# A change to a kernel

A Trainium2 kernel in raw Bass. Each change is traced through the code before it is run; then its result is given, and at the end why.

## The inputs

From the reference program:

~~~python
kernel_name = 'mk_conv_seq_d1_conv_nhwc256_r2_4ada1e'
~~~

The reference program's inputs, by name, type and shape:

~~~text
x: float32 [16, 32, 32, 128]
L0_conv_ln_gamma: float32 [128]
L0_conv_ln_beta: float32 [128]
L0_conv_mlp_w1: float32 [32, 4]
L0_conv_mlp_b1: float32 [32]
L0_conv_mlp_w2: float32 [4, 32]
L0_conv_mlp_b2: float32 [4]
L0_conv_in_w: float32 [256, 128]
L0_conv_in_b: float32 [256]
L0_conv_gru_wih_f: float32 [384, 256]
L0_conv_gru_whh_f: float32 [384, 128]
L0_conv_gru_bih_f: float32 [384]
L0_conv_gru_bhh_f: float32 [384]
L0_conv_gru_wih_b: float32 [384, 256]
L0_conv_gru_whh_b: float32 [384, 128]
L0_conv_gru_bih_b: float32 [384]
L0_conv_gru_bhh_b: float32 [384]
L0_conv_out_w: float32 [128, 256]
L0_conv_out_b: float32 [128]
~~~

## The kernel

This version passes the check below. Parts that the changes do not touch are left out, as marked.

~~~python
from contextlib import ExitStack
import concourse.bass as bass
from concourse import mybir
P = 128
B, H, WD, C = 16, 32, 32, 128
L = H * WD
DI = 2 * C
HID = 128
TB = 8
NBLK = L // TB
RING = 2 * TB
COLS = 2 * B
TPP = L // P
EDGE = 2 * TB
EARLY = 16
SLOTS = 4
JA = 2
J_PE = 3
N_PE = 13
BIG = 1.5 * 2.0 ** 12
NORM_MIN = 2.0 ** 5
TOP = 2.0 ** 14
EPS = 1e-5
F32 = mybir.dt.float32
BF16 = mybir.dt.bfloat16
F16 = mybir.dt.float16
I32 = mybir.dt.int32
ALU = mybir.AluOpType
ACT = mybir.ActivationFunctionType
AX = mybir.AxisListType.X
G_R, G_Z, G_N, G_HN = range(4)
C_IDENT = 0
C_LEFT = C_IDENT + P
C_LEFT_EDGE = C_LEFT + P
C_RIGHT = C_LEFT_EDGE + P
C_RIGHT_EDGE = C_RIGHT + P
C_DIFF = C_RIGHT_EDGE + P
C_RESIZE = C_DIFF + P
C_WEIGHTS = C_RESIZE + P
C_POOL = C_WEIGHTS + 3 * TPP
C_IND = C_POOL + 3 * TPP * 4
C_END = C_IND + 2 * P
# ... lines 43 to 51 left out
        src = min(max((i + 0.5) * (H + 2) / H - 0.5, 0.0), H + 1)
# ... lines 53 to 94 left out
def build(nc, x, gamma, beta, w1t, b1, w2t, b2, in_w, in_b, wiht, whht, bih, bhh, outwt, out_b, consts, out):
    ctx = ExitStack()
    def sb(name, shape, dt=F32):
        return ctx.enter_context(nc.sbuf_tensor(name, shape, dt))
    def sem(name):
        return ctx.enter_context(nc.semaphore(name))
# ... lines 101 to 103 left out
    tiles = big[:, :].rearrange("p (k c) -> p k c", c=C)
    xin = sb("xin", [P, SLOTS, TPP, C])
    stats = sb("stats", [P, SLOTS, TPP, 6])
    moments = sb("moments", [P, SLOTS, TPP, 2])
    std = sb("std", [P, SLOTS, TPP])
    rstd = sb("rstd", [P, SLOTS, TPP])
    shift = sb("shift", [P, SLOTS, TPP])
    gamma_row = sb("gamma_row", [P, C])
    weighted = sb("weighted", [P, TPP, C])
    gray = sb("gray", [P, B, TPP + 2])
    beta_sum = sb("beta_sum", [P, 1])
    ones = sb("ones", [P, P])
    gb = sb("gb", [P, 2])
    eps = sb("eps", [P, 1])
    table = sb("table", [P, 1])
    con = sb("con", [P, C_END])
    ind = sb("ind", [6, 2 * P], BF16)
    inw = sb("inw", [P, DI // P, C])
    inb = sb("inb", [P, DI // P])
    wih = sb("wih", [P, 2, DI // P, 3 * HID])
    whh = sb("whh", [P, 2, 3 * HID])
    wsplit = sb("wsplit", [P, 3, 2, 3 * HID], F16)
    square = sb("square", [P, 2 * 3 * HID])
    sums = sb("sums", [P, 1])
    norm = sb("norm", [P, 2])
    scale = sb("scale", [P, 2])
    sk = sb("sk", [P, 2])
    usual = sb("usual", [1, 1], I32)
    wcomb = sb("wcomb", [P, 2, 3 * HID])
    outw = sb("outw", [P, 2, C])
    bfold = sb("bfold", [P, 2, 3])
    bih_col = sb("bih_col", [P, 2, 3])
# ... lines 136 to 158 left out
    below = sb("below", [P, 3, B])
    mask = sb("mask", [P, B], I32)
    state = sb("state", [P, 2, RING + 1, 3 * B])
    drive = sb("drive", [P, 2, 3 * COLS])
# ... lines 163 to 165 left out
    pair = [ctx.enter_context(nc.psum_tensor(f"bank{i}", [P, 1024], F32)) for i in range(4)]
    bank = [pair[i // 2][:, 512 * (i % 2):512 * (i % 2 + 1)] for i in range(8)]
    R, Z = bank[0:2], bank[2:4]
    NX = (bank[4:6], bank[6:8])
    Y = [R[q][:, 2 * P:4 * P] for q in range(2)]
    def candidate_of(q, e, d):
        return NX[q][d][:, 2 * P + 2 * B * e:2 * P + 2 * B * (e + 1)]
    w_in = sem("w_in")
    first_in = sem("first_in")
    x_in = [sem(f"x_in{q}") for q in range(SLOTS)]
    stats_set = sem("stats_set")
    moments_set = sem("moments_set")
    std_set = sem("std_set")
    rstd_set = sem("rstd_set")
    shift_set = sem("shift_set")
    xhat_act = sem("xhat_act")
    xhat_pool = sem("xhat_pool")
    gray_sum = sem("gray_sum")
    select_rest = sem("select_rest")
    fold_set = sem("fold_set")
    link_g = sem("link_g")
    xT_set = sem("xT_set")
    seq_set = sem("seq_set")
    w_mm = sem("w_mm")
    link_v = sem("link_v")
    bias_split = sem("bias_split")
# ... lines 192 to 198 left out
    gray_set = sem("gray_set")
# ... lines 200 to 206 left out
    terms_set = sem("terms_set")
    high_set = sem("high_set")
    weights_set = sem("weights_set")
    scores_mm = sem("scores_mm")
# ... lines 211 to 225 left out
    drive_ready = [sem(f"drive_ready{d}") for d in range(2)]
    square_set = sem("square_set")
    norm_mm = sem("norm_mm")
    norm_set = sem("norm_set")
    scale_set = sem("scale_set")
    y_ready = sem("y_ready")
    y_used = sem("y_used")
    tile_in0 = sem("tile_in0")
    tile_in1 = sem("tile_in1")
    out_done = sem("out_done")
    tile_in = (tile_in0, tile_in1)
    x_tok = x.rearrange("b h w c -> b (h w) c")
    out_tok = out.rearrange("b h w c -> b (h w) c")
    x_part = x_tok.rearrange("b (p j) c -> b p (j c)", j=TPP)
    N_PARAM = 16
    N_FIRST = 4
    def place(s, d):
        return s if d == 0 else TB - 1 - s
    def state_of(r, d):
        return state[:, d, r // TB * TB + place(r % TB, d), :].rearrange("p (n k) -> p n k", k=3)
    def thirds_of(t, e, d):
        return t[:, e, 3 * B * d:3 * B * (d + 1)].rearrange("p (n k) -> p n k", k=3)
    def tile_of(k):
        early = k if k < EARLY else k - (NBLK - 2 * EARLY)
        return xin[:, early // TPP, early % TPP, :] if min(k, NBLK - 1 - k) < EARLY else tiles[:, k, :]
    block = ctx.enter_context(nc.Block())
    @block.sync
    def _(sp):
        def load_image(n):
            if n >= SLOTS:
                sp.wait_ge(gray_sum, n + (1 - SLOTS))
                sp.wait_ge(xT_set, n + (1 - SLOTS))
            sp.dma_start(xin[:, n % SLOTS].rearrange("p j c -> p (j c)"), x_part[n]).then_inc(x_in[n % SLOTS], 16)
        load_image(0)
        load_image(1)
        for dst, src in ((con[:, 0:P], consts[:, 0:P]), (gb[:, 0:1], gamma), (gb[:, 1:2], beta),
                         (gamma_row[:, :], gamma.rearrange("c a -> a c").to_broadcast((P, C)))):
            sp.dma_start(dst, src).then_inc(first_in, 16)
        load_image(2)
        load_image(3)
        params = (
            (inw[:, :, :], in_w.rearrange("(k p) c -> p k c", p=P)),
            (inb[:, :], in_b),
            (wih[:, 0], wiht[0].rearrange("(k p) m -> p k m", p=P)),
            (wih[:, 1], wiht[1].rearrange("(k p) m -> p k m", p=P)),
            (whh[:, 0], whht[0]), (whh[:, 1], whht[1]),
            (outw[:, 0], outwt[0:HID]), (outw[:, 1], outwt[HID:2 * HID]),
            (mlp1[:, :], w1t), (mlpb1[:, :], b1), (mlp2[:, :], w2t),
            (mlpb2[:, :], b2.to_broadcast((P, 4))),
            (bih_col[:, :, :], bih), (bhh_col[:, :, :], bhh), (bias_col[:, 8:9], out_b),
            (con[:, P:C_END], consts[:, P:C_END]),
        )
        assert len(params) == N_PARAM
        for n in range(SLOTS, B):
            load_image(n)
            if n < 2 * SLOTS:
                for dst, src in params[(n - SLOTS) * 4:(n - SLOTS + 1) * 4]:
                    sp.dma_start(dst, src).then_inc(w_in, 16)
        sp.wait_ge(select_done, 1)
        def tile_rows(t, k):
            return t[:, k * TB:(k + 1) * TB, :].rearrange("b s c -> s b c")
        def load_tiles(k, q, wait):
            if wait is not None:
                sp.wait_ge(y_used, wait)
            for kk in (k, k * -1 + (NBLK - 1)):
                sp.dma_start(tile_of(kk), tile_rows(x_tok, kk)).then_inc(tile_in[q], 16)
        load_tiles(0, 0, None)
        load_tiles(1, 1, None)
        for i in range(1, NBLK // 4):
            for q in range(2):
                if i * 2 + q == EARLY:
                    sp.wait_ge(select_rest, 1)
                load_tiles(i * 2 + q, q, i * 4 + (2 * q - 2))
        for i in range(NBLK // 4, NBLK // 2):
            for q in range(2):
                for d in range(2):
                    k = i * 2 + q
                    kk = k if d == 0 else k * -1 + (NBLK - 1)
                    sp.wait_ge(y_used, i * 4 + (2 * q + d + 1))
                    sp.dma_start(tile_rows(out_tok, kk), tile_of(kk)).then_inc(out_done, 16)
        sp.wait_ge(out_done, 16 * NBLK)
    N_INIT = 12
    @block.gpsimd
    def _(g):
# ... lines 310 to 315 left out
            thirds = drive[:, e, :].rearrange("p (n k) -> p n k", k=3)
            g.memset(thirds[:, :, 1], 0.0).then_inc(init_done, 1)
            g.memset(thirds[:, :, 2], -BIG).then_inc(init_done, 1)
        g.memset(halves[:, :, :, :, :], 0.0).then_inc(init_done, 1)
        g.memset(state[:, :, RING, :], 0.0).then_inc(init_done, 1)
        def normalise(n):
            q = n % SLOTS
            g.wait_ge(shift_set, n + 1)
            for j in range(JA, TPP):
                ins = g.tensor_scalar(xin[:, q, j, :], xin[:, q, j, :], rstd[:, q, j:j + 1], shift[:, q, j:j + 1],
                                      ALU.mult, ALU.add)
            ins.then_inc(xhat_pool, 1)
        g.wait_ge(first_in, 16 * N_FIRST)
        for n in range(B):
            normalise(n)
        links = [0]
        def link(ins):
            links[0] += 1
            ins.then_inc(link_g, 1)
            g.wait_ge(link_g, links[0])
        g.wait_ge(w_in, 16 * N_PARAM)
        g.wait_ge(fold_set, 1)
        total = bias_col[:, 0:8].rearrange("p (g d) -> p d g", d=2)
        link(g.tensor_tensor(total[:, :, 0:3], bfold[:, :, :], bih_col[:, :, :], ALU.add))
        link(g.tensor_tensor(total[:, :, 0:2], total[:, :, 0:2], bhh_col[:, :, 0:2], ALU.add))
        link(g.tensor_copy(total[:, :, 3], bhh_col[:, :, 2]))
        g.wait_ge(scale_set, 1)
        link(g.tensor_scalar(bias_col[:, 0:8], bias_col[:, 0:8], sk[:, 0:1], None, ALU.mult))
        for k in range(3):
            link(g.tensor_copy(bias_bf[:, k, :], bias_col[:, :]))
            if k < 2:
                link(g.tensor_tensor(bias_col[:, :], bias_col[:, :], bias_bf[:, k, :], ALU.subtract))
        g.tensor_copy(bias_part[:, :].rearrange("p (n k) -> p k n", k=3), bias_bf[:, :, :]).then_inc(bias_split, 1)
        g.tensor_copy(ind[:, :], con[0:6, C_IND:C_IND + 2 * P]).then_inc(cast_set, 1)
    @block.scalar
    def _(act):
        def deviation(n):
            q = n % SLOTS
            act.wait_ge(moments_set, n + 1)
            act.activation(std[:, q, :], moments[:, q, :, 1], ACT.Sqrt, bias=eps[:, 0:1]).then_inc(std_set, 1)
        def normalise(n):
            q = n % SLOTS
            act.wait_ge(shift_set, n + 1)
            for j in range(JA):
                ins = act.activation(xin[:, q, j, :], xin[:, q, j, :], ACT.Identity,
                                     bias=shift[:, q, j:j + 1], scale=rstd[:, q, j:j + 1])
            ins.then_inc(xhat_act, 1)
        def evacuate_rows(n):
            act.wait_ge(xT_set, n + 1)
            act.activation(seq[:, n, :].rearrange("c (p j) -> c p j", j=TPP),
                           pair[n % 2][:, :].rearrange("c (j p) -> c p j", j=TPP),
                           ACT.Identity, bias=gb[:, 1:2], scale=gb[:, 0:1]).then_inc(seq_set, 1)
        def evacuate_columns(n):
            act.activation(seq_v[:, n, :].rearrange("c (m j h) -> c j m h", m=WD // TPP, j=TPP),
                           pair[n % 2][:, :].rearrange("c (j h m) -> c j m h", j=TPP, m=WD // TPP),
                           ACT.Identity, bias=gb[:, 1:2], scale=gb[:, 0:1]).then_inc(seq_set, 1)
        act.wait_ge(eps_set, 1)
        act.activation(table[:, :], eps[:, :], ACT.Sqrt)
        deviation(0)
        act.wait_ge(first_in, 16 * N_FIRST)
        for n in range(B):
            normalise(n)
            if n > 0:
                evacuate_rows(n - 1)
            if n < B - 1:
                deviation(n + 1)
            if n > 0:
                evacuate_columns(n - 1)
            if n == 10:
                act.wait_ge(w_in, 16 * N_PARAM)
                act.activation(square[:, :], whh[:, :, :].rearrange("p d n -> p (d n)"), ACT.Square,
                               accum_out=sums[:, 0:1]).then_inc(square_set, 1)
            if n == 13:
                act.wait_ge(norm_mm, 1)
                act.activation(norm[:, 0:1], bank[5][:, 4 * B:4 * B + 1], ACT.Sqrt).then_inc(norm_set, 1)
            if n == 14:
                act.wait_ge(w_mm, 1)
                for d in range(2):
                    ins = act.copy(bfold[:, d, :], bank[6 + d][:, 3 * HID:3 * HID + 3])
                ins.then_inc(fold_set, 1)
        evacuate_rows(B - 1)
        evacuate_columns(B - 1)
        act.wait_ge(scale_set, 1)
        w_all = whh[:, :, :].rearrange("p d n -> p (d n)")
        parts = [wsplit[:, k].rearrange("p d n -> p (d n)") for k in range(3)]
        act.activation(parts[0], w_all, ACT.Identity, scale=sk[:, 0:1]).then_inc(high_set, 1)
        act.activation(parts[2], w_all, ACT.Identity, scale=sk[:, 1:2]).then_inc(weights_set, 1)
        for d in range(2):
            act.activation(wcomb[:, d, :], bank[6 + d][:, 0:3 * HID], ACT.Identity,
                           scale=sk[:, 0:1]).then_inc(fold_set, 1)
        act.wait_ge(bias_mm, 1)
        act.copy(bias6[:, :], bank[0][0:6, :])
        act.copy(obias[:, :], bank[1][0:3, 0:C]).then_inc(bias_rows, 1)
        act.wait_ge(logits_set, 1)
        act.activation(lg[:, :, :], lg[:, :, :], ACT.Exp).then_inc(exp_set, 1)
        act.activation(table[:, :], eps[:, :], ACT.Sigmoid)
        act.wait_ge(init_done, N_INIT)
        def body(base, inverse, negative):
            for r in range(RING):
                q, s, e = r // TB, r % TB, r % 2
                turn = base + (r + 1)
                for d in range(2):
                    at = place(s, d) * COLS + d * B
                    act.wait_ge(reset_pre[d], turn)
                    act.activation(rpair[:, e, 2 * B * d:2 * B * (d + 1)].rearrange("p (n k) -> p n k", k=2)[:, :, 1],
                                   R[q][:, at:at + B], ACT.Sigmoid, scale=inverse).then_inc(reset_and_hn[d], 1)
                    act.wait_ge(update_pre[d], turn)
                    act.activation(thirds_of(gain, e, d)[:, :, 1],
                                   Z[q][:, at:at + B], ACT.Sigmoid, scale=negative).then_inc(update_ready[d], 1)
                    act.wait_ge(cand_pre[d], turn)
                    act.activation(thirds_of(drive, e, d)[:, :, 0],
                                   candidate_of(q, e, d).rearrange("p (n k) -> p n k", k=2)[:, :, 1],
                                   ACT.Tanh, scale=negative).then_inc(drive_ready[d], 1)
        def recurrence(inverse, negative):
            for i in range(L // RING):
                body(i * RING, inverse, negative)
        is_usual = act.value_load(usual[0:1, 0:1], min_val=0, max_val=1)
        with act.If(is_usual == 1):
            recurrence(NORM_MIN / TOP, -NORM_MIN / TOP)
        with act.Else():
            recurrence(scale[:, 0:1], scale[:, 1:2])
    @block.tensor
    def _(pe):
        identity = con[:, C_IDENT:C_IDENT + P]
        def one(out, w, m, start=True):
            return nc.tensor.matmul(out, w, m, start=start, stop=True, skip_group_check=True)
        def transposes(n):
            pe.wait_ge(xhat_pool, n + 1)
            pe.wait_ge(xhat_act, n + 1)
            if n >= 2:
                pe.wait_ge(seq_set, 2 * n - 2)
            for j in range(TPP):
                ins = nc.tensor.transpose(pair[n % 2][:, j * P:(j + 1) * P], xin[:, n % SLOTS, j, :], identity)
            ins.then_inc(xT_set, 1)
        def gray_columns(n):
            pe.wait_ge(seq_set, 2 * n + 1)
            tokens = seq[:, n, :].rearrange("c (p j) -> c p j", j=TPP)
            for j in range(TPP - J_PE, TPP):
                at = n * J_PE + j - (TPP - J_PE)
                ins = one(bank[4][:, at:at + 1], tokens[:, :, j], ones[:, 0:1])
            ins.then_inc(gray_mm, 1)
        def products(d, k):
            return nc.tensor.matmul(bank[6 + d][:, 0:3 * HID], inw[:, k, :], wih[:, d, k, :],
                                    start=(k == 0), stop=(k == DI // P - 1), skip_group_check=True)
        def folded(d, g):
            for k in range(DI // P):
                ins = nc.tensor.matmul(bank[6 + d][:, 3 * HID + g:3 * HID + g + 1],
                                       wih[:, d, k, g * HID:(g + 1) * HID], inb[:, k:k + 1],
                                       start=False, stop=(k == DI // P - 1), skip_group_check=True)
            return ins
        pe.wait_ge(first_in, 16 * N_FIRST)
        for n in range(B):
            transposes(n)
            if n == 1:
                pe.wait_ge(init_done, N_INIT)
                one(bank[5][:, 4 * B + 1:4 * B + 2], ones[:, :], gb[:, 1:2]).then_inc(beta_mm, 1)
            if 2 <= n < N_PE + 2:
                gray_columns(n - 2)
            if n == 8:
                pe.wait_ge(w_in, 16 * N_PARAM)
            if 8 <= n < 12:
                products((n - 8) // 2, n % 2)
            if n == 12:
                pe.wait_ge(square_set, 1)
                one(bank[5][:, 4 * B:4 * B + 1], ones[:, :], sums[:, :]).then_inc(norm_mm, 1)
                for g in range(3):
                    folded(0, g)
            if n == 13:
                for g in range(3):
                    ins = folded(1, g)
                ins.then_inc(w_mm, 1)
        def matrix(at):
            return con[:, at:at + P]
        halo = bank[5][:, 0:2 * B].rearrange("p (e b) -> p e b", e=2)
        across_v = bank[5][:, P:P + B * (TPP + 2)]
        across_h = bank[4][:, 2 * P:3 * P]
        pe.wait_ge(gray_sum, B)
        pe.wait_ge(gray_set, 1)
        one(halo[:, 0, :], matrix(C_LEFT), gray[:, :, TPP])
        one(halo[:, 0, :], matrix(C_LEFT_EDGE), gray[:, :, 2], start=False)
        one(halo[:, 1, :], matrix(C_RIGHT), gray[:, :, 1])
        one(halo[:, 1, :], matrix(C_RIGHT_EDGE), gray[:, :, TPP - 1], start=False).then_inc(halo_mm, 1)
        pe.wait_ge(halo_set, 1)
        one(across_v, matrix(C_DIFF), gray[:, :, :].rearrange("p b j -> p (b j)")).then_inc(diff_mm, 1)
        pe.wait_ge(horiz_set, 1)
        one(across_h, matrix(C_RESIZE), horiz.rearrange("p b j -> p (b j)")).then_inc(resize_mm, 1)
        def pooled(which, values, first=False):
            for j in range(TPP):
                at = C_POOL + (which * TPP + j) * 4
                ins = one(bank[2][0:4, 0:B], con[:, at:at + 4], values[:, :, j], start=first and j == 0)
            return ins
        pe.wait_ge(seq_set, 2 * B)
# ... lines 508 to 511 left out
        for g in range(4):
            nc.tensor.transpose(bank[0][0:6, g * HID:(g + 1) * HID], bias_part[:, 6 * g:6 * g + 6], identity)
        nc.tensor.transpose(bank[1][0:3, 0:C], bias_part[:, 24:27], identity).then_inc(bias_mm, 1)
        pe.wait_ge(gap_set, 1)
        pooled(2, turned_gap).then_inc(scores_mm, 1)
        pe.wait_ge(scores_set, 1)
        one(bank[3][0:32, 0:B], mlp1[:, :], scores[:, :]).then_inc(hid_mm, 1)
        pe.wait_ge(terms_set, 1)
        one(bank[3][:, P:P + 4 * B], ones[0:32, :], terms[:, :, :].rearrange("k c b -> k (c b)")).then_inc(logits_mm, 1)
        pe.wait_ge(fold_set, 3)
        def mm(o, w, m, start=False):
            return nc.tensor.matmul(o, w, m, start=start, stop=True, skip_group_check=True)
        def nx(q, d):
            return NX[q][d][:, 0:2 * P].rearrange("p (s b k) -> p s b k", s=TB, k=2)
        def gate(banks, q):
            return banks[q][:, 0:TB * COLS].rearrange("p (s d b) -> p s d b", s=TB, d=2)
        def fill_bias(q, which):
            bk = (R if which == G_R else Z)[q]
            return mm(bk[:, 0:2 * TB * B], bias6[:, which * HID:(which + 1) * HID], ind[:, :], start=True)
        def fill_bias_half(q, which, d):
            k = 0 if which == G_HN else 1
            return mm(nx(q, d)[:, :, :, k], bias6[:, which * HID:(which + 1) * HID],
                      ind[:, :].rearrange("p (s d b) -> p s d b", s=TB, d=2)[:, :, d, :],
                      start=(which == G_HN))
        def fill_input(q, kblk, g, d):
            kk = kblk if d == 0 else NBLK - 1 - kblk
            src = seq[:, :, kk * TB:(kk + 1) * TB].rearrange("c b s -> c s b")
            w = wcomb[:, d, g * HID:(g + 1) * HID]
            if g == G_N:
                return mm(nx(q, d)[:, :, :, 1], w, src)
            return mm(gate(R if g == G_R else Z, q)[:, :, d, :], w, src)
        FILL_BIAS = [(fill_bias, G_R), (fill_bias_half, G_HN, 0), (fill_bias, G_Z), (fill_bias_half, G_HN, 1),
                     None, (fill_bias_half, G_N, 0), (fill_bias_half, G_N, 1), None]
        FILL_INPUT = [None, None, (G_R, 0), (G_R, 1), (G_Z, 0), (G_Z, 1), (G_N, 0), (G_N, 1)]
        def project(q, d, start=False):
            h = state[:, d, q * TB:(q + 1) * TB, :].rearrange("p s (b k) -> p (s b) k", k=3)[:, :, 1]
            return mm(Y[q][:, d * C:(d + 1) * C], h, outw[:, d, :], start=start)
        def output_bias(q):
            return mm(Y[q][:, 0:C], ones3[:, :], obias[:, :])
        def step(base, r, d):
# ... lines 552 to 554 left out
            out_of = {G_R: gate(R, q)[:, at, d, :], G_Z: gate(Z, q)[:, at, d, :], G_N: nx(q, d)[:, at, :, 0]}
            def run(g, parts):
                for k, h in parts:
                    ins = mm(out_of[g], wsplit[:, k, d, g * HID:(g + 1) * HID], h)
                return ins
# ... lines 560 to 565 left out
            parts = ((0, high), (1, high), (2, low))
            run(G_R, parts).then_inc(reset_pre[d], 1)
            run(G_N, parts).then_inc(reset_and_hn[d], 1)
            if not alone:
                pe.wait_ge(update_ready[o], others)
            run(G_Z, parts).then_inc(update_pre[d], 1)
        def body(base, kblk, last=False):
            for r in range(RING):
# ... lines 574 to 592 left out
        pe.wait_ge(cast_set, 2)
        pe.wait_ge(weights_set, 2)
        pe.wait_ge(init_done, N_INIT)
        for g in (G_R, G_Z):
# ... lines 597 to 615 left out
    def _(dve):
        v = nc.vector
        links = [0]
        def link(ins):
            links[0] += 1
            ins.then_inc(link_v, 1)
            dve.wait_ge(link_v, links[0])
        v.memset(ones3[:, :], 1.0).then_inc(cast_set, 1)
        v.memset(eps[:, :], EPS).then_inc(eps_set, 1)
        def statistics(n):
            q = n % SLOTS
            dve.wait_ge(x_in[q], 16 * (n // SLOTS) + 16)
            for j in range(TPP):
                ins = v.bn_stats(out=stats[:, q, j, :], in_=xin[:, q, j, :])
            ins.then_inc(stats_set, 1)
            dve.wait_ge(stats_set, n + 1)
            for j in range(TPP):
                ins = v.bn_aggr(out=moments[:, q, j, :], in_=stats[:, q, j, :])
            ins.then_inc(moments_set, 1)
        def scales(n):
            q = n % SLOTS
            dve.wait_ge(std_set, n + 1)
            v.reciprocal(rstd[:, q, :], std[:, q, :]).then_inc(rstd_set, 1)
            dve.wait_ge(rstd_set, n + 1)
            dve.wait_ge(moments_set, n + 1)
            v.scalar_tensor_tensor(out=shift[:, q, :], in0=moments[:, q, :, 0], scalar=-1.0, in1=rstd[:, q, :],
                                   op0=ALU.mult, op1=ALU.mult).then_inc(shift_set, 1)
        def gray_sums(n):
            dve.wait_ge(xhat_act, n + 1)
            dve.wait_ge(xhat_pool, n + 1)
            if n > 0:
                dve.wait_ge(gray_sum, n)
            for j in range(TPP - J_PE if n < N_PE else TPP):
                ins = v.scalar_tensor_tensor(out=weighted[:, j, :], in0=xin[:, n % SLOTS, j, :], scalar=1.0, in1=gamma_row[:, :],
                                             op0=ALU.mult, op1=ALU.mult, accum_out=gray[:, n, 1 + j:2 + j])
            ins.then_inc(gray_sum, 1)
        statistics(0)
        scales(0)
        dve.wait_ge(first_in, 16 * N_FIRST)
        for n in range(B):
            if n < B - 1:
                statistics(n + 1)
            if n > 0:
                gray_sums(n - 1)
            if n < B - 1:
                scales(n + 1)
            if n == 4:
                dve.wait_ge(beta_mm, 1)
                v.tensor_copy(beta_sum[:, :], bank[5][:, 4 * B + 1:4 * B + 2]).then_inc(beta_set, 1)
        dve.wait_ge(gray_mm, N_PE)
        dve.wait_ge(beta_set, 1)
        v.tensor_scalar(gray[:, 0:N_PE, TPP - J_PE + 1:TPP + 1],
                        bank[4][:, 0:N_PE * J_PE].rearrange("p (b j) -> p b j", j=J_PE),
                        beta_sum[:, 0:1], None, ALU.subtract).then_inc(gray_set, 1)
        gray_sums(B - 1)
        def absolute(dst, src):
            return v.scalar_tensor_tensor(out=dst, in0=src, scalar=-1.0, in1=src, op0=ALU.mult, op1=ALU.max)
        dve.wait_ge(norm_set, 1)
        link(v.tensor_scalar(norm[:, 0:1], norm[:, 0:1], NORM_MIN, None, ALU.max))
        link(v.tensor_scalar(norm[:, 1:2].bitcast(I32), norm[:, 0:1].bitcast(I32), 0x7F800000, None, ALU.bitwise_and))
        v.tensor_scalar(scale[:, 0:1], norm[:, 1:2], 1.0 / TOP, None, ALU.mult)
        link(v.tensor_scalar(scale[:, 1:2], norm[:, 1:2], -1.0 / TOP, None, ALU.mult))
        v.reciprocal(sk[:, :], scale[:, :])
        v.tensor_scalar(usual[:, :], norm[0:1, 1:2], NORM_MIN, None, ALU.is_le).then_inc(scale_set, 1)
        dve.wait_ge(halo_mm, 1)
        v.tensor_copy(gray[:, :, 0::TPP + 1].rearrange("p b e -> p e b"),
                      bank[5][:, 0:2 * B].rearrange("p (e b) -> p e b", e=2)).then_inc(halo_set, 1)
        dve.wait_ge(halo_set, 1)
        link(v.tensor_tensor(across, gray[:, :, 2:TPP + 2], gray[:, :, 0:TPP], ALU.subtract))
        absolute(horiz, across).then_inc(horiz_set, 1)
        dve.wait_ge(diff_mm, 1)
        link(v.tensor_copy(vert[:, :, :], bank[5][:, P:P + B * (TPP + 2)].rearrange("p (b j) -> p b j", b=B)))
        absolute(vert, vert).then_inc(vert_set, 1)
        dve.wait_ge(vert_set, 1)
        for k in range(3):
            tap = con[:, C_WEIGHTS + k * TPP:C_WEIGHTS + (k + 1) * TPP].unsqueeze(1).to_broadcast([P, B, TPP])
            ins = v.tensor_tensor(taps[:, k], vert[:, :, k:k + TPP], tap, ALU.mult)
        link(ins)
        link(v.tensor_tensor(taps[:, 0], taps[:, 0], taps[:, 1], ALU.add))
        link(v.tensor_tensor(taps[:, 0], taps[:, 0], taps[:, 2], ALU.add))
        dve.wait_ge(resize_mm, 1)
        link(v.tensor_tensor(across, bank[4][:, 2 * P:3 * P].rearrange("p (b j) -> p b j", b=B), taps[:, 0], ALU.subtract))
        absolute(turned_gap, across).then_inc(gap_set, 1)
        dve.wait_ge(high_set, 1)
        v.scalar_tensor_tensor(out=wsplit[:, 1].rearrange("p d n -> p (d n)"), in0=whh[:, :, :].rearrange("p d n -> p (d n)"),
                               scalar=sk[:, 0:1], in1=wsplit[:, 0].rearrange("p d n -> p (d n)"),
                               op0=ALU.mult, op1=ALU.subtract).then_inc(weights_set, 1)
        dve.wait_ge(scores_mm, 1)
        v.tensor_copy(scores[:, :], bank[2][0:4, 0:B]).then_inc(scores_set, 1)
        dve.wait_ge(hid_mm, 1)
        link(v.tensor_scalar(hid1[:, :], bank[3][0:32, 0:B], mlpb1[:, 0:1], 0.0, ALU.add, ALU.max))
        v.tensor_tensor(terms[:, :, :], hid1[:, :].unsqueeze(1).to_broadcast([32, 4, B]),
                        mlp2[:, :].unsqueeze(2).to_broadcast([32, 4, B]), ALU.mult).then_inc(terms_set, 1)
        dve.wait_ge(logits_mm, 1)
        link(v.tensor_tensor(lg[:, :, :], bank[3][:, P:P + 4 * B].rearrange("p (c b) -> p c b", c=4),
                             mlpb2[:, :].unsqueeze(2).to_broadcast([P, 4, B]), ALU.add))
        link(v.tensor_reduce(peak[:, :], lg[:, :, :].rearrange("p c b -> p b c"), AX, ALU.max))
        v.tensor_tensor(lg[:, :, :], lg[:, :, :], peak[:, :].unsqueeze(1).to_broadcast([P, 4, B]), ALU.subtract).then_inc(logits_set, 1)
        dve.wait_ge(exp_set, 1)
        link(v.tensor_reduce(total_p[:, :], lg[:, :, :].rearrange("p c b -> p b c"), AX, ALU.add))
# ... lines 716 to 722 left out
        def select(t0, t1):
            return v.copy_predicated(seq[:, :, t0:t1], mask[:, :].unsqueeze(2).to_broadcast([P, B, t1 - t0]),
                                     seq_v[:, :, t0:t1])
# ... lines 726 to 728 left out
        def add_output(j, d):
            dve.wait_ge(y_ready, j + 1)
            dve.wait_ge(tile_in[j % 2], min(32 * (j // 2 + 1), 8 * NBLK))
            kk = j if d == 0 else NBLK - 1 - j
            t = tile_of(kk)
            v.tensor_tensor(t, Y[j % 2][:, d * C:(d + 1) * C], t, ALU.add).then_inc(y_used, 1)
        def candidate(base, r, d):
            q, s, e = r // TB, r % TB, r % 2
            turn = base + (r + 1)
            at = place(s, d) * 2 * B
            dve.wait_ge(reset_and_hn[d], 2 * turn)
            v.tensor_tensor_scan(candidate_of(q, e, d),
                                 rpair[:, e, 2 * B * d:2 * B * (d + 1)], NX[q][d][:, at:at + 2 * B], 0.0,
                                 ALU.mult, ALU.add).then_inc(cand_pre[d], 1)
        def new_state(base, r, d):
            e, cols = r % 2, slice(3 * B * d, 3 * B * (d + 1))
            ring = r // TB * TB + place(r % TB, d)
            turn = base + (r + 1)
            dve.wait_ge(drive_ready[d], 2 * turn - 1)
            if turn == 1:
                dve.wait_ge(update_ready[d], turn)
            v.tensor_tensor_scan(state[:, d, ring, :], gain[:, e, cols], drive[:, e, cols], 0.0,
                                 ALU.mult, ALU.subtract).then_inc(state_ready[d], 1)
        def split_state(base, r, d):
            e = r % 2
            new = state_of(r, d)
            dve.wait_ge(state_ready[d], base + (r + 1))
            slot = r // TB * TB + place(r % TB, d)
            both = state[:, d, slot::RING - slot, 1::3]
            v.scalar_tensor_tensor(out=halves[:, e, d, :, :], in0=new[:, :, 2].unsqueeze(1).to_broadcast([P, 2, B]),
                                   scalar=-BIG, in1=both, op0=ALU.add, op1=ALU.subtract).then_inc(halves_ready[d], 1)
        def hold_state(base, r, d):
            e = r % 2
            old = state_of((r - 1) % RING, d)
            dve.wait_ge(update_ready[d], base + (r + 1))
            v.scalar_tensor_tensor(out=thirds_of(drive, e, d)[:, :, 1], in0=thirds_of(gain, e, d)[:, :, 1], scalar=-1.0,
                                   in1=old[:, :, 1], op0=ALU.add, op1=ALU.mult).then_inc(drive_ready[d], 1)
        SELECT_AT = (0, 1, 2, 3, 4, 6)
        SHARE = (0, 10, 20, 31)
        def select_piece(kblk, n):
            side, third = n % 2, n // 2
            t0, t1 = (EDGE + kblk * SHARE[-1] + SHARE[third + k] for k in range(2))
            return select(t0, t1) if side == 0 else select(L - t1, L - t0)
# ... lines 772 to 795 left out
def kernel(x, L0_conv_ln_gamma, L0_conv_ln_beta, L0_conv_mlp_w1, L0_conv_mlp_b1, L0_conv_mlp_w2, L0_conv_mlp_b2,
# ... lines 797 to 801 left out
    def both(f, b):
        return np.stack([np.asarray(f), np.asarray(b)])
    def turned(a):
        return np.ascontiguousarray(np.swapaxes(np.asarray(a), -1, -2))
    def column(a):
        return np.asarray(a)[:, None]
# ... lines 808 to 819 left out
    for name, a in arrays.items():
        a = np.ascontiguousarray(a)
        fed[f"in_{name}"] = a
        aps.append(nc.dram_tensor(f"in_{name}", a.shape, mybir.dt.from_np(a.dtype), kind="ExternalInput").ap())
    aps.append(nc.dram_tensor("out", (B, H, WD, C), F32, kind="ExternalOutput").ap())
# ... lines 825 to 828 left out
~~~

## The check

Each version is built for the chip and then run in the instruction-level simulator with its race detector on. The run must end, and the outputs must be finite and agree with the reference within bounds. A version can fail by a data race, a semaphore race, a deadlock, NaN or inf, wrong values, a read of memory that it has not written, or a refusal by the build. The simulator fills memory that was never written with NaN and refuses most reads of bytes that still belong to an earlier tile. The race detector takes semaphore waits and drains, with what follows from them, as order. Queue order serves between TensorE's matmuls and transposes, except in the row-tile case below; on another engine it does not order a compute instruction's write after an earlier compute instruction's read, whatever the distance. It also counts as data races, when nothing orders them, two engines on one PSUM bank and 32-partition quadrant, reads included; two matmuls from different row tiles of one tiling mode into one bank and quadrant; and two Pool instructions in which different Q7 cores both read or both write the same 16 partitions, the cores being counted from each operand's start partition. A wait on an engine's compute instruction covers its earlier compute instructions. Most reads of SBUF or PSUM bytes last written under another tensor's name are refused, padding included.

## Change 1, to the kernel above

~~~diff
--- before.py
+++ after.py
@@ -14,9 +14,9 @@
 EDGE = 2 * TB
 EARLY = 16
 SLOTS = 4
-JA = 2
-J_PE = 3
-N_PE = 13
+JD = 2
+J_PE = 7
+N_PE = 14
 BIG = 1.5 * 2.0 ** 12
 NORM_MIN = 2.0 ** 5
 TOP = 2.0 ** 14
@@ -107,7 +107,6 @@
     moments = sb("moments", [P, SLOTS, TPP, 2])
     std = sb("std", [P, SLOTS, TPP])
     rstd = sb("rstd", [P, SLOTS, TPP])
-    shift = sb("shift", [P, SLOTS, TPP])
     gamma_row = sb("gamma_row", [P, C])
     weighted = sb("weighted", [P, TPP, C])
     gray = sb("gray", [P, B, TPP + 2])
@@ -171,16 +170,18 @@
     def candidate_of(q, e, d):
         return NX[q][d][:, 2 * P + 2 * B * e:2 * P + 2 * B * (e + 1)]
     w_in = sem("w_in")
+    proj_in = sem("proj_in")
+    whh_in = sem("whh_in")
     first_in = sem("first_in")
     x_in = [sem(f"x_in{q}") for q in range(SLOTS)]
     stats_set = sem("stats_set")
     moments_set = sem("moments_set")
     std_set = sem("std_set")
     rstd_set = sem("rstd_set")
-    shift_set = sem("shift_set")
-    xhat_act = sem("xhat_act")
+    xhat_dve = sem("xhat_dve")
     xhat_pool = sem("xhat_pool")
     gray_sum = sem("gray_sum")
+    raw_gray = sem("raw_gray")
     select_rest = sem("select_rest")
     fold_set = sem("fold_set")
     link_g = sem("link_g")
@@ -237,8 +238,12 @@
     x_tok = x.rearrange("b h w c -> b (h w) c")
     out_tok = out.rearrange("b h w c -> b (h w) c")
     x_part = x_tok.rearrange("b (p j) c -> b p (j c)", j=TPP)
-    N_PARAM = 16
+    N_PARAM = 10
+    N_PROJ = 4
+    N_REC = 2
     N_FIRST = 4
+    def xhat_slot(n):
+        return n % SLOTS if n < B - 1 else (n + 1) % SLOTS
     def place(s, d):
         return s if d == 0 else TB - 1 - s
     def state_of(r, d):
@@ -261,25 +266,26 @@
         for dst, src in ((con[:, 0:P], consts[:, 0:P]), (gb[:, 0:1], gamma), (gb[:, 1:2], beta),
                          (gamma_row[:, :], gamma.rearrange("c a -> a c").to_broadcast((P, C)))):
             sp.dma_start(dst, src).then_inc(first_in, 16)
+        for dst, src in ((inw[:, :, :], in_w.rearrange("(k p) c -> p k c", p=P)), (inb[:, :], in_b),
+                         (wih[:, 0], wiht[0].rearrange("(k p) m -> p k m", p=P)),
+                         (wih[:, 1], wiht[1].rearrange("(k p) m -> p k m", p=P))):
+            sp.dma_start(dst, src).then_inc(proj_in, 16)
         load_image(2)
         load_image(3)
+        for d in range(2):
+            sp.dma_start(whh[:, d], whht[d]).then_inc(whh_in, 16)
         params = (
-            (inw[:, :, :], in_w.rearrange("(k p) c -> p k c", p=P)),
-            (inb[:, :], in_b),
-            (wih[:, 0], wiht[0].rearrange("(k p) m -> p k m", p=P)),
-            (wih[:, 1], wiht[1].rearrange("(k p) m -> p k m", p=P)),
-            (whh[:, 0], whht[0]), (whh[:, 1], whht[1]),
-            (outw[:, 0], outwt[0:HID]), (outw[:, 1], outwt[HID:2 * HID]),
             (mlp1[:, :], w1t), (mlpb1[:, :], b1), (mlp2[:, :], w2t),
             (mlpb2[:, :], b2.to_broadcast((P, 4))),
             (bih_col[:, :, :], bih), (bhh_col[:, :, :], bhh), (bias_col[:, 8:9], out_b),
+            (outw[:, 0], outwt[0:HID]), (outw[:, 1], outwt[HID:2 * HID]),
             (con[:, P:C_END], consts[:, P:C_END]),
         )
         assert len(params) == N_PARAM
         for n in range(SLOTS, B):
             load_image(n)
-            if n < 2 * SLOTS:
-                for dst, src in params[(n - SLOTS) * 4:(n - SLOTS + 1) * 4]:
+            if n >= SLOTS + 2:
+                for dst, src in params[(n - SLOTS) - 2:(n - SLOTS) - 1]:
                     sp.dma_start(dst, src).then_inc(w_in, 16)
         sp.wait_ge(select_done, 1)
         def tile_rows(t, k):
@@ -319,13 +325,14 @@
         g.memset(halves[:, :, :, :, :], 0.0).then_inc(init_done, 1)
         g.memset(state[:, :, RING, :], 0.0).then_inc(init_done, 1)
         def normalise(n):
-            q = n % SLOTS
-            g.wait_ge(shift_set, n + 1)
-            for j in range(JA, TPP):
-                ins = g.tensor_scalar(xin[:, q, j, :], xin[:, q, j, :], rstd[:, q, j:j + 1], shift[:, q, j:j + 1],
-                                      ALU.mult, ALU.add)
+            q, to = n % SLOTS, xhat_slot(n)
+            g.wait_ge(rstd_set, n + 1)
+            if to != q:
+                g.wait_ge(xT_set, n + (2 - SLOTS))
+            for j in range(JD, TPP):
+                ins = g.tensor_scalar(xin[:, to, j, :], xin[:, q, j, :], moments[:, q, j, 0:1], rstd[:, q, j:j + 1],
+                                      ALU.subtract, ALU.mult)
             ins.then_inc(xhat_pool, 1)
-        g.wait_ge(first_in, 16 * N_FIRST)
         for n in range(B):
             normalise(n)
         links = [0]
@@ -353,13 +360,6 @@
             q = n % SLOTS
             act.wait_ge(moments_set, n + 1)
             act.activation(std[:, q, :], moments[:, q, :, 1], ACT.Sqrt, bias=eps[:, 0:1]).then_inc(std_set, 1)
-        def normalise(n):
-            q = n % SLOTS
-            act.wait_ge(shift_set, n + 1)
-            for j in range(JA):
-                ins = act.activation(xin[:, q, j, :], xin[:, q, j, :], ACT.Identity,
-                                     bias=shift[:, q, j:j + 1], scale=rstd[:, q, j:j + 1])
-            ins.then_inc(xhat_act, 1)
         def evacuate_rows(n):
             act.wait_ge(xT_set, n + 1)
             act.activation(seq[:, n, :].rearrange("c (p j) -> c p j", j=TPP),
@@ -372,37 +372,35 @@
         act.wait_ge(eps_set, 1)
         act.activation(table[:, :], eps[:, :], ACT.Sqrt)
         deviation(0)
+        deviation(1)
         act.wait_ge(first_in, 16 * N_FIRST)
+        w_all = whh[:, :, :].rearrange("p d n -> p (d n)")
+        parts = [wsplit[:, k].rearrange("p d n -> p (d n)") for k in range(3)]
         for n in range(B):
-            normalise(n)
-            if n > 0:
-                evacuate_rows(n - 1)
-            if n < B - 1:
-                deviation(n + 1)
-            if n > 0:
-                evacuate_columns(n - 1)
-            if n == 10:
-                act.wait_ge(w_in, 16 * N_PARAM)
-                act.activation(square[:, :], whh[:, :, :].rearrange("p d n -> p (d n)"), ACT.Square,
-                               accum_out=sums[:, 0:1]).then_inc(square_set, 1)
-            if n == 13:
-                act.wait_ge(norm_mm, 1)
-                act.activation(norm[:, 0:1], bank[5][:, 4 * B:4 * B + 1], ACT.Sqrt).then_inc(norm_set, 1)
-            if n == 14:
+            evacuate_rows(n)
+            if n + 2 < B:
+                deviation(n + 2)
+            evacuate_columns(n)
+            if n == 4:
+                act.wait_ge(whh_in, 16 * N_REC)
+                act.activation(square[:, :], w_all, ACT.Square, accum_out=sums[:, 0:1]).then_inc(square_set, 1)
+            if n == 5:
                 act.wait_ge(w_mm, 1)
                 for d in range(2):
                     ins = act.copy(bfold[:, d, :], bank[6 + d][:, 3 * HID:3 * HID + 3])
                 ins.then_inc(fold_set, 1)
-        evacuate_rows(B - 1)
-        evacuate_columns(B - 1)
-        act.wait_ge(scale_set, 1)
-        w_all = whh[:, :, :].rearrange("p d n -> p (d n)")
-        parts = [wsplit[:, k].rearrange("p d n -> p (d n)") for k in range(3)]
-        act.activation(parts[0], w_all, ACT.Identity, scale=sk[:, 0:1]).then_inc(high_set, 1)
-        act.activation(parts[2], w_all, ACT.Identity, scale=sk[:, 1:2]).then_inc(weights_set, 1)
-        for d in range(2):
-            act.activation(wcomb[:, d, :], bank[6 + d][:, 0:3 * HID], ACT.Identity,
-                           scale=sk[:, 0:1]).then_inc(fold_set, 1)
+            if n == 7:
+                act.wait_ge(norm_mm, 1)
+                act.activation(norm[:, 0:1], bank[5][:, 4 * B:4 * B + 1], ACT.Sqrt).then_inc(norm_set, 1)
+            if n == 11:
+                act.wait_ge(scale_set, 1)
+                act.activation(parts[0], w_all, ACT.Identity, scale=sk[:, 0:1]).then_inc(high_set, 1)
+            if n == 12:
+                act.activation(parts[2], w_all, ACT.Identity, scale=sk[:, 1:2]).then_inc(weights_set, 1)
+            if n == 13:
+                for d in range(2):
+                    act.activation(wcomb[:, d, :], bank[6 + d][:, 0:3 * HID], ACT.Identity,
+                                   scale=sk[:, 0:1]).then_inc(fold_set, 1)
         act.wait_ge(bias_mm, 1)
         act.copy(bias6[:, :], bank[0][0:6, :])
         act.copy(obias[:, :], bank[1][0:3, 0:C]).then_inc(bias_rows, 1)
@@ -441,11 +439,11 @@
             return nc.tensor.matmul(out, w, m, start=start, stop=True, skip_group_check=True)
         def transposes(n):
             pe.wait_ge(xhat_pool, n + 1)
-            pe.wait_ge(xhat_act, n + 1)
+            pe.wait_ge(xhat_dve, n + 1)
             if n >= 2:
                 pe.wait_ge(seq_set, 2 * n - 2)
             for j in range(TPP):
-                ins = nc.tensor.transpose(pair[n % 2][:, j * P:(j + 1) * P], xin[:, n % SLOTS, j, :], identity)
+                ins = nc.tensor.transpose(pair[n % 2][:, j * P:(j + 1) * P], xin[:, xhat_slot(n), j, :], identity)
             ins.then_inc(xT_set, 1)
         def gray_columns(n):
             pe.wait_ge(seq_set, 2 * n + 1)
@@ -471,19 +469,18 @@
                 one(bank[5][:, 4 * B + 1:4 * B + 2], ones[:, :], gb[:, 1:2]).then_inc(beta_mm, 1)
             if 2 <= n < N_PE + 2:
                 gray_columns(n - 2)
-            if n == 8:
-                pe.wait_ge(w_in, 16 * N_PARAM)
-            if 8 <= n < 12:
-                products((n - 8) // 2, n % 2)
-            if n == 12:
+            if n < 2:
+                pe.wait_ge(proj_in, 16 * N_PROJ)
+                for k in range(DI // P):
+                    products(n, k)
+            if 2 <= n < 4:
+                for g in range(3):
+                    ins = folded(n - 2, g)
+                if n == 3:
+                    ins.then_inc(w_mm, 1)
+            if n == 6:
                 pe.wait_ge(square_set, 1)
                 one(bank[5][:, 4 * B:4 * B + 1], ones[:, :], sums[:, :]).then_inc(norm_mm, 1)
-                for g in range(3):
-                    folded(0, g)
-            if n == 13:
-                for g in range(3):
-                    ins = folded(1, g)
-                ins.then_inc(w_mm, 1)
         def matrix(at):
             return con[:, at:at + P]
         halo = bank[5][:, 0:2 * B].rearrange("p (e b) -> p e b", e=2)
@@ -636,47 +633,68 @@
             q = n % SLOTS
             dve.wait_ge(std_set, n + 1)
             v.reciprocal(rstd[:, q, :], std[:, q, :]).then_inc(rstd_set, 1)
+        def normalise(n):
+            q, to = n % SLOTS, xhat_slot(n)
             dve.wait_ge(rstd_set, n + 1)
             dve.wait_ge(moments_set, n + 1)
-            v.scalar_tensor_tensor(out=shift[:, q, :], in0=moments[:, q, :, 0], scalar=-1.0, in1=rstd[:, q, :],
-                                   op0=ALU.mult, op1=ALU.mult).then_inc(shift_set, 1)
+            if to != q:
+                dve.wait_ge(xT_set, n + (2 - SLOTS))
+            for j in range(JD):
+                ins = v.tensor_scalar(xin[:, to, j, :], xin[:, q, j, :], moments[:, q, j, 0:1], rstd[:, q, j:j + 1],
+                                      ALU.subtract, ALU.mult)
+            ins.then_inc(xhat_dve, 1)
         def gray_sums(n):
-            dve.wait_ge(xhat_act, n + 1)
-            dve.wait_ge(xhat_pool, n + 1)
+            own = TPP - J_PE if n < N_PE else TPP
+            dve.wait_ge(xhat_dve, n + 1)
+            if own > JD:
+                dve.wait_ge(xhat_pool, n + 1)
             if n > 0:
                 dve.wait_ge(gray_sum, n)
-            for j in range(TPP - J_PE if n < N_PE else TPP):
+            for j in range(own):
                 ins = v.scalar_tensor_tensor(out=weighted[:, j, :], in0=xin[:, n % SLOTS, j, :], scalar=1.0, in1=gamma_row[:, :],
                                              op0=ALU.mult, op1=ALU.mult, accum_out=gray[:, n, 1 + j:2 + j])
             ins.then_inc(gray_sum, 1)
+        def raw_gray_sums(n):
+            q = n % SLOTS
+            dve.wait_ge(gray_sum, n)
+            for j in range(TPP):
+                ins = v.scalar_tensor_tensor(out=weighted[:, j, :], in0=xin[:, q, j, :], scalar=moments[:, q, j, 0:1],
+                                             in1=gamma_row[:, :], op0=ALU.subtract, op1=ALU.mult,
+                                             accum_out=gray[:, n, 1 + j:2 + j])
+            ins.then_inc(raw_gray, 1)
+            dve.wait_ge(raw_gray, 1)
+            v.tensor_tensor(gray[:, n, 1:TPP + 1], gray[:, n, 1:TPP + 1], rstd[:, q, :], ALU.mult).then_inc(gray_sum, 1)
+        def weight_scale():
+            dve.wait_ge(norm_set, 1)
+            link(v.tensor_scalar(norm[:, 0:1], norm[:, 0:1], NORM_MIN, None, ALU.max))
+            link(v.tensor_scalar(norm[:, 1:2].bitcast(I32), norm[:, 0:1].bitcast(I32), 0x7F800000, None, ALU.bitwise_and))
+            v.tensor_scalar(scale[:, 0:1], norm[:, 1:2], 1.0 / TOP, None, ALU.mult)
+            link(v.tensor_scalar(scale[:, 1:2], norm[:, 1:2], -1.0 / TOP, None, ALU.mult))
+            v.reciprocal(sk[:, :], scale[:, :])
+            v.tensor_scalar(usual[:, :], norm[0:1, 1:2], NORM_MIN, None, ALU.is_le).then_inc(scale_set, 1)
         statistics(0)
         scales(0)
+        normalise(0)
         dve.wait_ge(first_in, 16 * N_FIRST)
         for n in range(B):
             if n < B - 1:
                 statistics(n + 1)
-            if n > 0:
-                gray_sums(n - 1)
-            if n < B - 1:
+                gray_sums(n)
                 scales(n + 1)
+                normalise(n + 1)
             if n == 4:
                 dve.wait_ge(beta_mm, 1)
                 v.tensor_copy(beta_sum[:, :], bank[5][:, 4 * B + 1:4 * B + 2]).then_inc(beta_set, 1)
+            if n == 10:
+                weight_scale()
+        raw_gray_sums(B - 1)
         dve.wait_ge(gray_mm, N_PE)
         dve.wait_ge(beta_set, 1)
         v.tensor_scalar(gray[:, 0:N_PE, TPP - J_PE + 1:TPP + 1],
                         bank[4][:, 0:N_PE * J_PE].rearrange("p (b j) -> p b j", j=J_PE),
                         beta_sum[:, 0:1], None, ALU.subtract).then_inc(gray_set, 1)
-        gray_sums(B - 1)
         def absolute(dst, src):
             return v.scalar_tensor_tensor(out=dst, in0=src, scalar=-1.0, in1=src, op0=ALU.mult, op1=ALU.max)
-        dve.wait_ge(norm_set, 1)
-        link(v.tensor_scalar(norm[:, 0:1], norm[:, 0:1], NORM_MIN, None, ALU.max))
-        link(v.tensor_scalar(norm[:, 1:2].bitcast(I32), norm[:, 0:1].bitcast(I32), 0x7F800000, None, ALU.bitwise_and))
-        v.tensor_scalar(scale[:, 0:1], norm[:, 1:2], 1.0 / TOP, None, ALU.mult)
-        link(v.tensor_scalar(scale[:, 1:2], norm[:, 1:2], -1.0 / TOP, None, ALU.mult))
-        v.reciprocal(sk[:, :], scale[:, :])
-        v.tensor_scalar(usual[:, :], norm[0:1, 1:2], NORM_MIN, None, ALU.is_le).then_inc(scale_set, 1)
         dve.wait_ge(halo_mm, 1)
         v.tensor_copy(gray[:, :, 0::TPP + 1].rearrange("p b e -> p e b"),
                       bank[5][:, 0:2 * B].rearrange("p (e b) -> p e b", e=2)).then_inc(halo_set, 1)
~~~

### Trace

1. The diff, hunk by hunk.
 - Constants: JA goes, JD = 2 comes; J_PE becomes 7 and N_PE 14.
 - `shift` and its semaphore go. `xhat_act` becomes `xhat_dve`; `proj_in`, `whh_in` and `raw_gray` are added.
 - N_PARAM becomes 10, with N_PROJ = 4 and N_REC = 2; `xhat_slot(n)` sends image 15 to slot 0.
 - SP: projection and recurrent weights load early on their own semaphores; the ten other params load one per image from n = 6.
 - Pool: normalises j 2..7 from `moments` and `rstd`; its `first_in` wait is removed.
 - ACT: no normalise; `deviation` runs two images ahead; the `w_in` wait is gone; weight work moves to n = 4, 5, 7, 11, 12, 13.
 - PE: waits `xhat_dve`; products move to n = 0, 1, folds to n = 2, 3, the norm matmul to n = 6; the `w_in` wait at n = 8 is removed.
 - DVE: normalises j 0..1, adds `raw_gray_sums(15)`, and moves `weight_scale` to n = 10.

2. Param count. The list has mlp1, mlpb1, mlp2, mlpb2, bih_col, bhh_col, bias_col, two outw and con: ten. The slice `params[(n - SLOTS) - 2:(n - SLOTS) - 1]` gives index 0 at n = 6 and 9 at n = 15. `w_in` therefore ends at 160 = 16 * N_PARAM, and the assert holds. The last entry, `con[:, P:C_END]`, is issued after `load_image(15)`.

3. Does the two-image lead of `deviation` deadlock? DVE trip 0 does `statistics(1)`, then `scales(1)` waits `std_set` 2, which comes from `deviation(1)` ahead of ACT's loop. Middle trip, DVE n = 6: `scales(7)` needs `deviation(7)`, issued in ACT trip 5 after `evacuate_rows(5)`, which needs transposes(5), whose xhat came in DVE trip 4. Last: `scales(15)` in trip 14 needs ACT trip 13. The dependencies run backwards, so there is no cycle.

4. Do the moved weight waits hang? ACT n = 5 needs `w_mm` from PE n = 3. PE n = 6 needs `square_set` from ACT n = 4. ACT n = 7 needs `norm_mm` from PE n = 6. DVE n = 10 needs `norm_set` from ACT n = 7, and ACT n = 11 needs `scale_set` from DVE n = 10. Each producer comes in an earlier trip and needs nothing from its consumer.

5. Can `moments` or `rstd` be overwritten while Pool still reads them? For image 4, `statistics(4)` waits x_in[0] at 32. That DMA was issued after `xT_set` 1, and transposes(0) waited `xhat_pool` 1 and `xhat_dve` 1. Pool's and DVE's reads of slot 0 are thus finished before bn_aggr(4) and reciprocal(4).

6. Image 15 goes from slot 3 to slot 0. Both engines wait `xT_set` 15 + 2 - 4 = 13, so image 12 is transposed. DVE's read of slot 0 in gray_sums(12) is covered because gray_sums(13) waits `gray_sum` 13. For Pool, own = 1 at n = 12, so only j = 0 is read there, while Pool writes j 2..7. `raw_gray_sums(15)` reads the untouched slot 3, then waits `raw_gray` before multiplying by rstd; sum((x - mean) * gamma) * rstd is the right value. `gray_sum` reaches 15 + 1 = 16.

7. PSUM. Gray columns use 14 * 7 = 98 columns of bank 4, below across_h at 256; `gray_mm` reaches 14 at PE n = 15. Banks 6 and 7: products start at k = 0, and folds use start=False on columns 384..386, whose bits were cleared, so they overwrite and then add, as the Trainium skill's PSUM page states. Does the norm write to bank 5 at n = 6 meet DVE's beta read at n = 4? transposes(6) waits `xhat_dve` 7, which comes from normalise(6) in DVE trip 5, after that copy. Ordered.

8. New early operands. products wait `proj_in` 64, which covers inw, inb and both wih; square waits `whh_in` 32. gb, gamma_row and identity keep `first_in`. Pool's dropped `first_in` guarded nothing its new normalise reads.

9. Removed waits on `w_in`. ACT's wait at n = 10 protected whh, now covered by `whh_in`. PE's `pe.wait_ge(w_in, 16 * N_PARAM)` at n = 8 protected the weights, but also everything PE read afterwards. Which later PE reads depend on it? The first is `one(halo[:, 0, :], matrix(C_LEFT), gray[:, :, TPP])`, which reads con columns from C_LEFT = 128 on. `first_in` covers only `con[:, 0:P]`; these columns belong to the tenth `w_in` DMA.

10. Does another wait supply that order? The lines just ahead are `pe.wait_ge(gray_sum, B)` and `pe.wait_ge(gray_set, 1)`, both incremented by DVE. DVE's waits up to there are x_in, std_set, rstd_set, moments_set, xhat_dve, xhat_pool, gray_sum, raw_gray, first_in, beta, norm, link and gray_mm. Behind them, ACT waits `whh_in`, PE `proj_in`, and Pool waits `w_in` only after its last normalise, with nothing PE has waited on following. None carries `w_in`.

11. Could image 15's landing imply that con landed? The con DMA is issued after it on the same queue, and the Trainium skill's DMA page says completion is not FIFO and only the completion semaphore orders a dependent access. So the halo matmul's read of con and the DMA's write are unordered on every schedule. The following C_LEFT_EDGE, C_RIGHT, C_DIFF and C_RESIZE reads, and DVE's read of C_WEIGHTS through `tap`, have the same gap. The left-out PE lines come after the halo matmuls and cannot close it.

12. Weighing. Slots, counts, banks and liveness hold up. One fault remains: PE reads `con[:, P:C_END]` with no wait on its load. By timing the data probably lands while image 15 is processed, so stale or NaN bytes are less likely, but the race detector needs an order and finds none. The forecast is a data race between the con load and the halo matmul.

Verdict before the run: it fails with a data race (chance of passing: 4 in 100).

### Result

The version failed with a data race.

~~~text
RaceCondition: Single-core race (core 0)
READ(con) without proper synchronization with prior op WRITE(con) that updates w_in to 160, but this READ only waited on w_in >= 0. The prior op is SDMA packets on HWDGE queue of SP (qSPDynamicHW) engines 0,1,2,3,4,5,6,7,8,9,10,11,12,13,14,15 (#35 on engine 0).
Prior Instruction I-111 :  SP DMACopy out=[dt.float32@con_set+128:[[1272, 128], [1, 1144]]] in=[dt.float32@in_consts_set+128:[[1272, 128], [1, 1144]]] queue=qSPDynamicHW mode=Copy oob_is_err=True cce_op=AluOpType.bypass single_packet=False ant_dge_precooked=True  update:S[w_in]+=16
Current Instruction I-25717 :  PE Matmult wait:S[gray_set]>=1 out=[dt.float32@bank2_set+512:[[1024, 128], [1, 16]]] in=[dt.float32@gray_set+8:[[160, 128], [10, 16]], dt.float32@con_set+128:[[1272, 128], [1, 128]]] start_tensor_calc=True stop_tensor_calc=True tile_size=(128, 128) tile_position=(0, 0) 
~~~

## Trying a fix

Steps 9 to 11 found this fault. Instruction I-111 writes con from column 128 and brings w_in to 160; I-25717 is the C_LEFT matmul, whose w_in count is 0. PE needs the full-count wait after its loop, before that matmul.

~~~diff
--- before.py
+++ after.py
@@ -487,4 +487,5 @@
         across_v = bank[5][:, P:P + B * (TPP + 2)]
         across_h = bank[4][:, 2 * P:3 * P]
+        pe.wait_ge(w_in, 16 * N_PARAM)
         pe.wait_ge(gray_sum, B)
         pe.wait_ge(gray_set, 1)
~~~

The full count of 160 covers all ten loads, so PE's later reads of con, mlp1 and outw are ordered. DVE's reads of C_WEIGHTS, mlpb1 and mlpb2 follow halo_mm and inherit it. SP issues the last load after image 15, whose waits need only gray_sum and xT_set at 12, so no cycle arises. The remaining risk is a second race, hidden by this one, in the moved weight work or in a line left out. Chance of passing: 90 in 100.

The patched version passed the check.

The run confirms that the missing wait was the only fault the check finds; the patched version was not run on a chip. The patch cures it: the halo matmuls now start after con has landed. It gives up only the freedom to start them before the other nine loads on `w_in`, outw among them, have landed, and keeps the early projection and recurrent loads. No other printed place needs mending.

## Why change 1 failed

The deciding rule is in the Trainium skill's DMA page: only the full completion increment says that the data has landed, and queue order is no substitute. In the passing kernel PE's `pe.wait_ge(w_in, 16 * N_PARAM)` at n == 8 covered all 16 loads, con included. A chip is exposed too: a late landing would feed stale bytes to the matmul. How often was not run.

The trace in hindsight. The forecast was right, and steps 9 to 11 decided it. One list is incomplete: step 10 gives DVE's waits without `stats_set` and `xT_set`. Neither carries `w_in`, since DVE itself raises the first and PE the second, so the conclusion stands. Step 12's "the data probably lands while image 15 is processed" is a guess about timing, and no run shows it. Of step 11's further pairs the message names none; in the patched version they stand behind the new wait, the `tap` read through `halo_mm`. That version's pass also settles, for the simulator only, the doubts closed in steps 3 to 8, such as image 15's move to slot 0 and the early weight loads.

To carry over. When a semaphore that counted many loads is split and its wait removed or narrowed, list every later read on that engine, and on engines that follow it, that relied on the old wait. Each needs something behind it that shows the load complete, such as its own engine's wait for the load's full completion count or a wait on an engine that has waited for it; here `con[:, P:C_END]` kept its load but lost its wait.
